# Reordering the layer-norm, transpose and FFN pipeline of the tail, with LayerNorm ring slots released by norm number

A Trainium2 kernel in raw Bass, reviewed for correctness before it was run.

## The reference

~~~python
import numpy as np
import jax
import jax.numpy as jnp
def _softmax(x, axis=-1):
    return jax.nn.softmax(x, axis=axis)
def _gelu(x):
    return jax.nn.gelu(x, approximate=True)
def _silu(x):
    return jax.nn.silu(x)
def _sigmoid(x):
    return jax.nn.sigmoid(x)
def _layernorm(x, axis=-1, eps=1e-05):
    m = jnp.mean(x, axis=axis, keepdims=True)
    v = jnp.var(x, axis=axis, keepdims=True)
    return (x - m) / jnp.sqrt(v + eps)
def _scatter_add(tgt, idx, src, axis=0):
    return tgt.at[idx].add(src)
def _segment_sum(src, seg, n):
    return jax.ops.segment_sum(src, seg, n)
kernel_name = 'mk_seq_postln_d2_jaxref_r8_6aff57'
def setup_inputs(seed: int=0):
    np.random.seed(seed)
    _w = jnp.asarray
    def _L0_attn_setup():
        import jax, jax.numpy as jnp
        import numpy as np
        NF4 = jnp.array([-1.0, -0.6961928009986877, -0.5250730514526367, -0.39491748809814453, -0.28444138169288635, -0.18477343022823334, -0.09105003625154495, 0.0, 0.07958029955625534, 0.16093020141124725, 0.24611230194568634, 0.33791524171829224, 0.44070982933044434, 0.5626170039176941, 0.7229568362236023, 1.0], dtype=jnp.float32)
        BLOCK = 64
        def _dequant(codes, scales):
            w = NF4[codes]
            O, I = w.shape
            w = w.reshape(O, I // BLOCK, BLOCK) * scales[:, :, None]
            return w.reshape(O, I)
        def _lin_lora(x, W, A, B):
            base = jnp.einsum('bsh,oh->bso', x, W)
            lora = jnp.einsum('bsr,or->bso', jnp.einsum('bsh,rh->bsr', x, A), B)
            return base + lora
        H, I, R, BT, S = (512, 1792, 16, 2, 256)
        key = jax.random.key(seed)
        ks = jax.random.split(key, 12)
        x = jax.random.normal(ks[0], (BT, S, H), jnp.float32)
        codes_attn = jax.random.randint(ks[1], (4, H, H), 0, 16, jnp.int32)
        scales_attn = jax.random.uniform(ks[2], (4, H, H // BLOCK), jnp.float32) * 0.02
        codes_gu = jax.random.randint(ks[3], (2, I, H), 0, 16, jnp.int32)
        scales_gu = jax.random.uniform(ks[4], (2, I, H // BLOCK), jnp.float32) * 0.02
        codes_down = jax.random.randint(ks[5], (H, I), 0, 16, jnp.int32)
        scales_down = jax.random.uniform(ks[6], (H, I // BLOCK), jnp.float32) * 0.02
        lora_A_h = jax.random.normal(ks[7], (6, R, H), jnp.float32) * 0.02
        lora_A_down = jax.random.normal(ks[8], (R, I), jnp.float32) * 0.02
        lora_B_attn = jax.random.normal(ks[9], (4, H, R), jnp.float32) * 0.02
        lora_B_gu = jax.random.normal(ks[10], (2, I, R), jnp.float32) * 0.02
        lora_B_down = jax.random.normal(ks[11], (H, R), jnp.float32) * 0.02
        return dict(x=x, codes_attn=codes_attn, scales_attn=scales_attn, codes_gu=codes_gu, scales_gu=scales_gu, codes_down=codes_down, scales_down=scales_down, lora_A_h=lora_A_h, lora_A_down=lora_A_down, lora_B_attn=lora_B_attn, lora_B_gu=lora_B_gu, lora_B_down=lora_B_down)
    _L0_attn_in = _L0_attn_setup()
    def _L0_ffn_setup():
        import jax, jax.numpy as jnp
        import numpy as np
        NF4 = jnp.array([-1.0, -0.6961928009986877, -0.5250730514526367, -0.39491748809814453, -0.28444138169288635, -0.18477343022823334, -0.09105003625154495, 0.0, 0.07958029955625534, 0.16093020141124725, 0.24611230194568634, 0.33791524171829224, 0.44070982933044434, 0.5626170039176941, 0.7229568362236023, 1.0], dtype=jnp.float32)
        BLOCK = 64
        SCALING = 16.0 / 64.0
        key = jax.random.key(seed)
        k0, k1, k2, k3, k4 = jax.random.split(key, 5)
        B, S, D_in, D_out, r = (4, 256, 512, 512, 64)
        x = jax.random.normal(k0, (B, S, D_in), dtype=jnp.float32)
        codes = jax.random.randint(k1, (D_out, D_in), 0, 16, dtype=jnp.int32)
        absmax = jax.random.uniform(k2, (D_out, D_in // BLOCK), minval=0.01, maxval=1.0, dtype=jnp.float32)
        lora_A = jax.random.normal(k3, (r, D_in), dtype=jnp.float32) * 0.02
        lora_B = jax.random.normal(k4, (D_out, r), dtype=jnp.float32) * 0.02
        return {'x': x, 'codes': codes, 'absmax': absmax, 'lora_A': lora_A, 'lora_B': lora_B}
    _L0_ffn_in = _L0_ffn_setup()
    def _L1_attn_setup():
        import jax, jax.numpy as jnp
        import numpy as np
        H = 512
        D = H // 4
        key = jax.random.key(seed)
        k1, k2, k3, k4, k5 = jax.random.split(key, 5)
        x = jax.random.normal(k1, (4, 512, H), dtype=jnp.float32)
        s_in = 1.0 / np.sqrt(H)
        Wqkv = jax.random.normal(k2, (H, 3 * D), dtype=jnp.float32) * s_in
        bqkv = jax.random.normal(k3, (3 * D,), dtype=jnp.float32) * 0.01
        Wo = jax.random.normal(k4, (D, H), dtype=jnp.float32) * (1.0 / np.sqrt(D))
        bo = jax.random.normal(k5, (H,), dtype=jnp.float32) * 0.01
        return {'x': x, 'Wqkv': Wqkv, 'bqkv': bqkv, 'Wo': Wo, 'bo': bo}
    _L1_attn_in = _L1_attn_setup()
    def _L1_ffn_setup():
        import jax, jax.numpy as jnp
        import numpy as np
        BATCH, SEQ, D = (2, 256, 512)
        K, TOPK, RANK = (64, 16, 16)
        ALPHA = 32.0
        SCALING = ALPHA / RANK
        key = jax.random.key(seed)
        k1, k2, k3, k4 = jax.random.split(key, 4)
        x = jax.random.normal(k1, (BATCH, SEQ, D), dtype=jnp.float32)
        A = jax.random.normal(k2, (K, RANK, D), dtype=jnp.float32) * 0.02
        B = jax.random.normal(k3, (K, D, RANK), dtype=jnp.float32) * 0.02
        Wr = jax.random.normal(k4, (K, D), dtype=jnp.float32) * 0.02
        return {'x': x, 'A': A, 'B': B, 'Wr': Wr}
    _L1_ffn_in = _L1_ffn_setup()
    _d = {'L0_attn_x': _L0_attn_in['x'], 'L0_attn_codes_attn': _L0_attn_in['codes_attn'], 'L0_attn_scales_attn': _L0_attn_in['scales_attn'], 'L0_attn_codes_gu': _L0_attn_in['codes_gu'], 'L0_attn_scales_gu': _L0_attn_in['scales_gu'], 'L0_attn_codes_down': _L0_attn_in['codes_down'], 'L0_attn_scales_down': _L0_attn_in['scales_down'], 'L0_attn_lora_A_h': _L0_attn_in['lora_A_h'], 'L0_attn_lora_A_down': _L0_attn_in['lora_A_down'], 'L0_attn_lora_B_attn': _L0_attn_in['lora_B_attn'], 'L0_attn_lora_B_gu': _L0_attn_in['lora_B_gu'], 'L0_attn_lora_B_down': _L0_attn_in['lora_B_down'], 'L0_ffn_codes': _L0_ffn_in['codes'], 'L0_ffn_absmax': _L0_ffn_in['absmax'], 'L0_ffn_lora_A': _L0_ffn_in['lora_A'], 'L0_ffn_lora_B': _L0_ffn_in['lora_B'], 'L1_attn_Wqkv': _L1_attn_in['Wqkv'], 'L1_attn_bqkv': _L1_attn_in['bqkv'], 'L1_attn_Wo': _L1_attn_in['Wo'], 'L1_attn_bo': _L1_attn_in['bo'], 'L1_ffn_A': _L1_ffn_in['A'], 'L1_ffn_B': _L1_ffn_in['B'], 'L1_ffn_Wr': _L1_ffn_in['Wr']}
    _x0 = _d['L0_attn_x']
    _d['L0_attn_x'] = jax.random.normal(jax.random.fold_in(jax.random.key(seed), 1), (2, 512, 512), dtype=_x0.dtype)
    del _x0
    return _d
def reference(L0_attn_x, L0_attn_codes_attn, L0_attn_scales_attn, L0_attn_codes_gu, L0_attn_scales_gu, L0_attn_codes_down, L0_attn_scales_down, L0_attn_lora_A_h, L0_attn_lora_A_down, L0_attn_lora_B_attn, L0_attn_lora_B_gu, L0_attn_lora_B_down, L0_ffn_codes, L0_ffn_absmax, L0_ffn_lora_A, L0_ffn_lora_B, L1_attn_Wqkv, L1_attn_bqkv, L1_attn_Wo, L1_attn_bo, L1_ffn_A, L1_ffn_B, L1_ffn_Wr):
    def _L0_attn_ref(x, codes_attn, scales_attn, codes_gu, scales_gu, codes_down, scales_down, lora_A_h, lora_A_down, lora_B_attn, lora_B_gu, lora_B_down):
        import jax, jax.numpy as jnp
        import numpy as np
        NF4 = jnp.array([-1.0, -0.6961928009986877, -0.5250730514526367, -0.39491748809814453, -0.28444138169288635, -0.18477343022823334, -0.09105003625154495, 0.0, 0.07958029955625534, 0.16093020141124725, 0.24611230194568634, 0.33791524171829224, 0.44070982933044434, 0.5626170039176941, 0.7229568362236023, 1.0], dtype=jnp.float32)
        BLOCK = 64
        def _dequant(codes, scales):
            w = NF4[codes]
            O, I = w.shape
            w = w.reshape(O, I // BLOCK, BLOCK) * scales[:, :, None]
            return w.reshape(O, I)
        def _lin_lora(x, W, A, B):
            base = jnp.einsum('bsh,oh->bso', x, W)
            lora = jnp.einsum('bsr,or->bso', jnp.einsum('bsh,rh->bsr', x, A), B)
            return base + lora
        q = _lin_lora(x, _dequant(codes_attn[0], scales_attn[0]), lora_A_h[0], lora_B_attn[0])
        k = _lin_lora(x, _dequant(codes_attn[1], scales_attn[1]), lora_A_h[1], lora_B_attn[1])
        v = _lin_lora(x, _dequant(codes_attn[2], scales_attn[2]), lora_A_h[2], lora_B_attn[2])
        attn = (q + k + v) / 3.0
        o = _lin_lora(attn, _dequant(codes_attn[3], scales_attn[3]), lora_A_h[3], lora_B_attn[3])
        x1 = x + o
        g = _lin_lora(x1, _dequant(codes_gu[0], scales_gu[0]), lora_A_h[4], lora_B_gu[0])
        u = _lin_lora(x1, _dequant(codes_gu[1], scales_gu[1]), lora_A_h[5], lora_B_gu[1])
        h = jax.nn.silu(g) * u
        d = _lin_lora(h, _dequant(codes_down, scales_down), lora_A_down, lora_B_down)
        return x1 + d
    def _L0_ffn_ref(x, codes, absmax, lora_A, lora_B):
        import jax, jax.numpy as jnp
        import numpy as np
        NF4 = jnp.array([-1.0, -0.6961928009986877, -0.5250730514526367, -0.39491748809814453, -0.28444138169288635, -0.18477343022823334, -0.09105003625154495, 0.0, 0.07958029955625534, 0.16093020141124725, 0.24611230194568634, 0.33791524171829224, 0.44070982933044434, 0.5626170039176941, 0.7229568362236023, 1.0], dtype=jnp.float32)
        BLOCK = 64
        SCALING = 16.0 / 64.0
        D_out, D_in = codes.shape
        W = (NF4[codes].reshape(D_out, D_in // BLOCK, BLOCK) * absmax[:, :, None]).reshape(D_out, D_in)
        base = jnp.einsum('bsd,od->bso', x, W)
        lora = jnp.einsum('bsr,or->bso', jnp.einsum('bsd,rd->bsr', x, lora_A), lora_B) * SCALING
        return base + lora
    def _L1_attn_ref(x, Wqkv, bqkv, Wo, bo):
        import jax, jax.numpy as jnp
        import numpy as np
        H = 512
        D = H // 4
        B, S, C = x.shape
        d = C // 4
        qkv = jnp.einsum('bsc,cf->bsf', x, Wqkv) + bqkv
        qkv = qkv.reshape(B, S, 3, d)
        q, k, v = (qkv[:, :, 0], qkv[:, :, 1], qkv[:, :, 2])
        scale = 1.0 / jnp.sqrt(jnp.float32(d)).astype(x.dtype)
        attn = jnp.einsum('bqd,bkd->bqk', q, k) * scale
        attn = jax.nn.softmax(attn, axis=-1)
        out = jnp.einsum('bqk,bkd->bqd', attn, v)
        return jnp.einsum('bqd,dc->bqc', out, Wo) + bo
    def _L1_ffn_ref(x, A, B, Wr):
        import jax, jax.numpy as jnp
        import numpy as np
        BATCH, SEQ, D = (2, 256, 512)
        K, TOPK, RANK = (64, 16, 16)
        ALPHA = 32.0
        SCALING = ALPHA / RANK
        prefix = x.shape[:-1]
        xf = x.reshape(-1, x.shape[-1])
        N = xf.shape[0]
        scores = xf @ Wr.T
        top_vals, top_idx = jax.lax.top_k(scores, TOPK)
        gates = jax.nn.softmax(top_vals, axis=-1)
        G = jnp.zeros((N, K), xf.dtype).at[jnp.arange(N)[:, None], top_idx].set(gates)
        h = jnp.einsum('nd,krd->nkr', xf, A)
        out = jnp.einsum('nkr,kdr->nd', h * G[:, :, None], B)
        return (out * SCALING).reshape(*prefix, -1)
    x = L0_attn_x
    x = _layernorm(x + _L0_attn_ref(x, L0_attn_codes_attn, L0_attn_scales_attn, L0_attn_codes_gu, L0_attn_scales_gu, L0_attn_codes_down, L0_attn_scales_down, L0_attn_lora_A_h, L0_attn_lora_A_down, L0_attn_lora_B_attn, L0_attn_lora_B_gu, L0_attn_lora_B_down), axis=-1)
    x = _layernorm(x + _L0_ffn_ref(x, L0_ffn_codes, L0_ffn_absmax, L0_ffn_lora_A, L0_ffn_lora_B), axis=-1)
    x = _layernorm(x + _L1_attn_ref(x, L1_attn_Wqkv, L1_attn_bqkv, L1_attn_Wo, L1_attn_bo), axis=-1)
    x = _layernorm(x + _L1_ffn_ref(x, L1_ffn_A, L1_ffn_B, L1_ffn_Wr), axis=-1)
    return x
_drawn_inputs = setup_inputs
def setup_inputs(seed=0):
    import zlib
    import numpy as np
    out = dict(_drawn_inputs(seed))
    spreads = {}
    factors = {'L0_attn_scales_attn': 8.0,
     'L0_attn_scales_gu': 8.0,
     'L0_attn_scales_down': 8.0,
     'L0_attn_lora_A_h': 8.0,
     'L0_attn_lora_A_down': 8.0,
     'L0_attn_lora_B_attn': 8.0,
     'L0_attn_lora_B_gu': 8.0,
     'L0_attn_lora_B_down': 8.0,
     'L0_ffn_lora_A': 8.0,
     'L0_ffn_lora_B': 8.0,
     'L1_attn_bqkv': 5.074,
     'L1_attn_bo': 5.753,
     'L1_ffn_A': 3.037,
     'L1_ffn_B': 3.03,
     'L1_ffn_Wr': 3.456}
    for name, (base, spread) in spreads.items():
        noise = np.random.default_rng([zlib.crc32(name.encode()), seed]).standard_normal(out[name].shape)
        drawn = base * np.exp(spread * noise) if base else spread * noise
        out[name] = jnp.asarray(drawn.astype(out[name].dtype))
    for name, factor in factors.items():
        out[name] = (out[name] * factor).astype(out[name].dtype)
    return out
~~~

## The kernel before

This version passed the check below.

Parts that the change does not touch are left out, as marked.

~~~python
from contextlib import ExitStack
import concourse.bass as bass
from concourse import mybir
P = 128
H = 512
KT = H // P
TOK = 1024
TT = TOK // P
SEQ = 512
NB = TOK // SEQ
TPB = SEQ // P
FF = 1792
NF = FF // P
QB = 64
RANK = 16
FFN_RANK = 64
HD = 128
EXPERTS, TOPK, ERANK = 64, 16, 16
ER = EXPERTS * ERANK
EPC = H // ERANK
LORA_SCALE = 16.0 / 64.0
EXPERT_SCALE = 32.0 / ERANK
EPS = 1e-5
ATTN_SCALE = float(HD) ** -0.5
TAKEN = -3.0e38
# ... lines 26 to 28 left out
ALU = mybir.AluOpType
ACT = mybir.ActivationFunctionType
AX_X = mybir.AxisListType.X
# ... lines 32 to 35 left out
def line(sign, a, b):
    slope = sign * (NF4[b] - NF4[a]) / (b - a)
    return slope, sign * NF4[a] - slope * a
UPPER = [line(1, 8, 9), line(1, 10, 11), line(1, 12, 13), line(1, 14, 15)]
LOWER = [line(-1, 6, 5), line(-1, 4, 3), line(-1, 2, 1), (1.5 * (NF4[0] - NF4[1]), -NF4[0])]
GROUPS = [range(f, f + 2) for f in range(0, NF, 2)]
FFN_AT = {5 + 2 * k: k for k in range(KT)}
def chunk_list():
# ... lines 44 to 46 left out
    for f in range(1, NF):
        chunks += [("g", f + 1), ("u", f + 1)] if f + 1 < NF else []
        chunks += [("d", f)]
        chunks += [("f", FFN_AT[f])] if f in FFN_AT else []
    return chunks
CHUNKS = chunk_list()
NJ = len(CHUNKS)
MERGED = [c for c in CHUNKS if c[0] in "ovdf"]
SPLIT = [c for c in CHUNKS if c[0] not in "qk"]
SCALED = [c for c in CHUNKS if c[0] not in "qkv"]
RING_CODES = 3
RING_W = 3
RING_PLANE = 3
RING_H = 5
RING_GU = 2
RING_LN = 4
def vector_order():
# ... lines 64 to 66 left out
        order.append(("lut", c))
        if j and CHUNKS[j - 1] in SPLIT:
            order.append(("split", CHUNKS[j - 1]))
    for j in range(16):
        lut(CHUNKS[j])
    order.extend(("xsplit", i) for i in range(KT))
    lut(("g", 0))
    order.extend(("m1", i) for i in range(KT))
    order.extend(("xsplit", i) for i in range(KT, 2 * KT))
    lut(("u", 0))
    order.extend(("x1", n) for n in range(3))
    order.append(("bprep", 0))
    lut(("g", 1))
    order.extend(("x1", n) for n in range(3, 6))
    lut(("u", 1))
    order.extend(("x1", n) for n in range(6, 8))
    order.extend(("p", b) for b in range(NB))
    for f in range(NF):
        downs = downs_beside(f)
        ahead = [("g", f + 1), ("u", f + 1)] if 1 <= f < NF - 1 else [None, None]
        for b, c in enumerate(ahead):
            if c:
                lut(c)
            elif f == NF - 1 and b == 0:
                lut(("d", f))
            order.append(("silu", 2 * f + b))
            order.extend(downs[2 * b:2 * b + 1])
            if b and f < NF - 1:
                lut(("d", f))
            if b and f in FFN_AT:
                lut(("f", FFN_AT[f]))
            order.append(("h", 2 * f + b))
            order.extend(downs[2 * b + 1:2 * b + 2])
    order.append(("split", CHUNKS[-1]))
    return order
def downs_beside(f):
    g = f // 2 - 1
    return [("down", g, t) for t in range(4 * (f % 2), 4 * (f % 2) + 4)] if g >= 0 else []
def tensor_order():
    order = []
    for f in range(NF):
        downs = downs_beside(f)
        for b in range(NB):
            order.append(("gate", 2 * f + b))
            order.extend(downs[2 * b:2 * b + 1])
            order.append(("up", 2 * f + b))
            order.extend(downs[2 * b + 1:2 * b + 2])
            if b == 0:
                order.append(("lora", ("d", f)))
            elif f in FFN_AT:
                order.append(("lora", ("f", FFN_AT[f])))
    return order
def tail_order():
    order = []
    gi = len(GROUPS) - 1
    for r in range(TT + 6):
        if r < TT:
            order += [("down", gi, t) for t in range(2 * r, min(2 * r + 2, TT))]
            order.append(("stat", 0, r))
        if 0 <= r - 1 < TT:
            order.append(("norm", 0, r - 1))
        if 0 <= r - 2 < TT:
            order.append(("turn", 0, r - 2))
        if 0 <= r - 3 < TT:
            order.append(("ffn", r - 3))
            order.append(("stat", 1, r - 3))
        if 0 <= r - 4 < TT:
            order.append(("norm", 1, r - 4))
        if 0 <= r - 5 < TT:
            order.append(("turn", 1, r - 5))
    for b in range(NB):
        order += [("qkv", b), ("vturn", b)]
        order += [("s", b, 0), ("s", b, 1), ("pturn", b, 0), ("s", b, 2), ("pturn", b, 1), ("s", b, 3),
                  ("pturn", b, 2), ("pturn", b, 3), ("ot", b)]
        order += [("wo", TPB * b + i) for i in range(TPB)]
    for r in range(TT + 6):
        if 0 <= r - 2 < TT:
            order.append(("turn", 2, r - 2))
        if 0 <= r - 4 < TT:
            order.append(("hturn", r - 4))
        if 0 <= r - 3 < TT:
            order.append(("score", r - 3))
        if 0 <= r - 5 < TT:
            order.append(("stat", 3, r - 5))
        if r < TT:
            order.append(("stat", 2, r))
        if 0 <= r - 1 < TT:
            order.append(("norm", 2, r - 1))
        if 0 <= r - 5 < TT:
            order.append(("norm", 3, r - 5))
        if 0 <= r - 3 < TT:
            order.append(("h", r - 3))
        if 0 <= r - 4 < TT:
            order.append(("mix", r - 4))
    return order
def build(nc, codes, scales, scales_qkv, eye, xT, loA_o, loB_o, loA_qkv, loB_qkv, loA_gu, loB_gu,
          loA_d, loB_d, loA_f, loB_f, w_qkv, b_qkv, w_o, b_o, ex_A, ex_B, w_r, out):
    with ExitStack() as ctx:
        bn6 = ctx.enter_context(nc.sbuf_tensor("bn6", [P, RING_LN, 6], F32))
        mv = ctx.enter_context(nc.sbuf_tensor("mv", [P, RING_LN, 2], F32))
        veps = ctx.enter_context(nc.sbuf_tensor("veps", [P, RING_LN], F32))
        rstd = ctx.enter_context(nc.sbuf_tensor("rstd", [P, RING_LN], F32))
        neg_half = ctx.enter_context(nc.sbuf_tensor("neg_half", [P, 1], F32))
        low_rows = ctx.enter_context(nc.sbuf_tensor("low_rows", [P, 1], F32))
        base = (nc.sbuf_base + 63) // 64 * 64
        def at(name, kb, shape, dt=F32):
            return nc.alloc_sbuf_tensor_at(name, shape, dt, offset=base + int(kb * 1024))
        def sem(name):
            return ctx.enter_context(nc.semaphore(name))
        code = at("code", 0, [P, RING_CODES, 512], I32)
        scale = at("scale", 6, [P, RING_CODES, 512])
        half = at("half", 12, [P, 2, 512])
        halves = at("halves", 16, [P, 2, 2, 512])
        wf = at("wf", 24, [P, RING_W, 512])
        act_f = at("act_f", 30, [P, 2, 512])
        xs = at("xs", 34, [P, KT, TOK])
        x_hi = at("x_hi", 50, [P, KT, TOK], F32R)
        x_lo = at("x_lo", 66, [P, KT, TOK], F32R)
        m1_hi = at("m1_hi", 82, [P, KT, H], F32R)
        m1_lo = at("m1_lo", 90, [P, KT, H], F32R)
        h_hi = at("h_hi", 50, [P, RING_H, TOK], F32R)
        h_lo = at("h_lo", 70, [P, RING_H, TOK], F32R)
        rows = at("rows", 98, [P, TT, H])
        bgu_raw = at("bgu_raw", 98, [P, 2, FF])
        a4_raw = at("a4_raw", 112, [P, KT, P])
        wq_hi = at("wq_hi", 146, [P, KT, H], F32R)
# ... lines 193 to 264 left out
        bank = [ctx.enter_context(nc.psum_tensor(f"bank{i}", [P, 512], F32)) for i in range(8)]
# ... lines 266 to 323 left out
        var_ready = sem("var_ready")
        rstd_ready = sem("rstd_ready")
        norm_done = sem("norm_done")
        turn_ready = sem("turn_ready")
        turnhi_done = sem("turnhi_done")
        turnlo_done = sem("turnlo_done")
        ffn_ready = sem("ffn_ready")
        attn_in = sem("attn_in")
        bo_in = sem("bo_in")
        ea_in = sem("ea_in")
        eb_in = sem("eb_in")
        whi_done = sem("whi_done")
        wlo_done = sem("wlo_done")
        bo_added = sem("bo_added")
        qkv_ready = sem("qkv_ready")
        qkvhi_done = sem("qkvhi_done")
        qklo_done = sem("qklo_done")
        s_ready = sem("s_ready")
        max_done = sem("max_done")
        nmax_done = sem("nmax_done")
        exp_done = sem("exp_done")
        rinv_done = sem("rinv_done")
        oT_ready = sem("oT_ready")
        oThi_done = sem("oThi_done")
        oTlo_done = sem("oTlo_done")
        wo_ready = sem("wo_ready")
        res_done = sem("res_done")
        score_ready = sem("score_ready")
        top_step = sem("top_step")
        gexp_done = sem("gexp_done")
        gate_done = sem("gate_done")
        gsum_done = sem("gsum_done")
        ginv_done = sem("ginv_done")
        hid_ready = sem("hid_ready")
        hg_done = sem("hg_done")
        mix_ready = sem("mix_ready")
        out_done = sem("out_done")
        V, T = vector_order(), tensor_order()
        TAIL = tail_order()
        def split_no(c):
            return SPLIT.index(c) + 1
        def group_of(f):
            return next(i for i, g in enumerate(GROUPS) if f in g)
        def down_bank(gi, t):
            return bank[7] if gi < len(GROUPS) - 1 else bank[7 - t % 2]
        def slot_free_down(f):
            return TT * (group_of(f - RING_H) + 1)
        turn_no = {}
        n = 0
        for x in TAIL:
            if x[0] in ("turn", "vturn", "pturn", "hturn"):
                turn_no[x] = n
                n += 2 if x[0] == "hturn" else 1
        rows_no = {x: i for i, x in enumerate(x for x in TAIL if x[0] in ("ffn", "wo", "mix"))}
        norm_no = {x[1:]: i for i, x in enumerate(x for x in TAIL if x[0] == "norm")}
        stat_no = {x[1:]: i for i, x in enumerate(x for x in TAIL if x[0] == "stat")}
        def rows_free(i):
            x = next(x for x, m in rows_no.items() if m == i - 2)
            if x[0] == "ffn":
                return norm_done, norm_no[(1, x[1])] + 1
            if x[0] == "wo":
                return res_done, x[1] + 1
            return res_done, TT + x[1] + 1
        def dest(c):
            kind, k = c
            if kind == "o":
                return wo_hi[:, k, :], wo_lo[:, k, :]
            if kind == "v":
                return wq_hi[:, k, :], wq_lo[:, k, :]
            if kind in "gu":
                g = "gu".index(kind)
                return gu_hi[:, k % RING_GU, g, :, :], gu_lo[:, k % RING_GU, g, :, :]
            if kind == "d":
                return wd_hi[:, k % RING_H, :], wd_lo[:, k % RING_H, :]
            return wff_hi[:, k, :], wff_lo[:, k, :]
        def shaped(c, w):
            return w.rearrange("p (k o) -> p k o", k=KT) if c[0] in "gu" else w
        def late_weights():
            pieces = []
            for k in range(KT):
                pieces.append((wqkv_raw[:, k, :], wqkv_hi[:, k, :], wqkv_lo[:, k, :], attn_in, 64))
            pieces.append((wout_raw[:, :], wout_hi[:, :], wout_lo[:, :], attn_in, 64))
            for k in range(KT):
                for h in range(ER // 512):
                    cut = slice(h * 512, (h + 1) * 512)
                    pieces.append((ea_raw[:, k, cut], ea_hi[:, k, cut], ea_lo[:, k, cut], ea_in, 16))
            for m in range(ER // P):
                pieces.append((eb_raw[:, m, :], eb_hi[:, m, :], eb_lo[:, m, :], eb_in, 16))
            return pieces
        N_EA, N_ATTN = KT * (ER // 512), KT + 1
        late_at = {x: n for n, x in enumerate([("turn", 0, t) for t in range(3, TT)]
                                              + [("turn", 1, t) for t in range(TT)]
                                              + [("s", b, q) for b in range(NB) for q in range(TPB)])}
        block = ctx.enter_context(nc.Block())
        @block.sync
        def _(sp):
            for j, c in enumerate(CHUNKS):
                s = j % RING_CODES
                if c == ("o", 3):
                    sp.dma_start(xs[:, :, :], xT).then_inc(x_in, 16)
                if c == ("k", 1):
                    sp.dma_start(bgu_raw[:, :, :], loB_gu).then_inc(bgu_in, 16)
                    sp.dma_start(a4_raw[:, :, :], loA_gu).then_inc(a4_in, 16)
                if c == ("k", 2):
                    sp.dma_start(la_d[:, :], loA_d).then_inc(lorad_in, 16)
                    sp.dma_start(lb_d[:, :], loB_d).then_inc(lorad_in, 16)
                if c == ("g", 3):
                    sp.wait_ge(x1_ready, NB * KT)
                    sp.dma_start(la_f[:, :], loA_f).then_inc(loraf_in, 16)
                    sp.dma_start(lb_f[:, :], loB_f).then_inc(loraf_in, 16)
                if j >= RING_CODES:
                    sp.wait_ge(lut_step, 6 * (j - RING_CODES + 1))
                sp.dma_start(code[:, s, :], codes[j]).then_inc(codes_in[s], 16)
# ... lines 437 to 458 left out
            for t in range(TT):
                sp.wait_ge(norm_done, norm_no[(3, t)] + 1)
                sp.dma_start(out[t * P:(t + 1) * P, :], rows[:, t, :]).then_inc(out_done, 16)
            sp.wait_ge(out_done, 16 * TT)
        @block.gpsimd
        def _(pool):
            pool.memset(neg_half[:, :], -0.5).then_inc(neg_half_set, 1)
            mults = 0
            for item in V:
                kind = item[0]
                if kind == "lut":
                    c = item[1]
                    j = CHUNKS.index(c)
                    w = wf[:, j % RING_W, :]
                    pool.wait_ge(lut_step, 6 * (j + 1))
                    if j >= RING_W:
                        before = [x for x in CHUNKS[:j - RING_W + 1] if x in SPLIT]
                        if before:
                            pool.wait_ge(lo_done, split_no(before[-1]))
                        pool.wait_ge(weight_ready, j)
                    pool.tensor_tensor(w, halves[:, j % 2, 0, :], halves[:, j % 2, 1, :],
                                       ALU.subtract).then_inc(diff_done, 1)
                    pool.wait_ge(diff_done, j + 1)
                    done = mult_done if c[0] in "kv" else weight_ready
                    mults += c[0] in "kv"
                    if c in SCALED:
                        i = SCALED.index(c)
                        pool.wait_ge(scale_in[i % RING_CODES], 32 * (i // RING_CODES + 1))
                        pool.tensor_tensor(w, w, scale[:, i % RING_CODES, :], ALU.mult).then_inc(done, 1)
                    else:
                        pool.wait_ge(sqkv_in, 16)
                        wv = w.rearrange("p (b e) -> p b e", e=QB)
                        sv = sc_qkv[:, "qkv".index(c[0]) * KT + c[1], :].unsqueeze(2)
                        pool.tensor_tensor(wv, wv, sv.to_broadcast([P, H // QB, QB]), ALU.mult)\
                            .then_inc(done, 1)
                    if c[0] in "kv":
                        pool.wait_ge(mult_done, mults)
                        pool.wait_ge(weight_ready, j)
                        pool.tensor_tensor(w, w, wf[:, (j - 1) % RING_W, :], ALU.add)\
                            .then_inc(weight_ready, 1)
                elif kind == "split":
                    c = item[1]
                    hi, lo = dest(c)
                    pool.wait_ge(hi_done, split_no(c))
                    w = wf[:, CHUNKS.index(c) % RING_W, :]
                    pool.tensor_tensor(lo, shaped(c, w), hi.bitcast(F32), ALU.subtract).then_inc(lo_done, 1)
                elif kind == "h":
                    n = item[1]
                    f, b = n // NB, n % NB
                    hs = slice(b * SEQ, (b + 1) * SEQ)
                    pool.wait_ge(hhi_done, n + 1)
                    pool.tensor_tensor(h_lo[:, f % RING_H, hs], act_f[:, n % 2, :],
                                       h_hi[:, f % RING_H, hs].bitcast(F32), ALU.subtract).then_inc(hlo_done, 1)
            def late(item):
                if item in late_at:
                    raw, hi, lo, _, _ = late_weights()[late_at[item]]
                    pool.wait_ge(whi_done, late_at[item] + 1)
                    pool.tensor_tensor(lo, raw, hi.bitcast(F32), ALU.subtract).then_inc(wlo_done, 1)
            for item in TAIL:
                if item[0] == "stat":
                    i = stat_no[item[1:]]
                    pool.wait_ge(neg_half_set, 1)
                    pool.wait_ge(var_ready, i + 1)
                    s = i % RING_LN
                    if i >= RING_LN:
                        pool.wait_ge(norm_done, i - RING_LN + 1)
                    pool.tensor_tensor(rstd[:, s:s + 1], veps[:, s:s + 1], neg_half[:, :], ALU.pow)\
                        .then_inc(rstd_ready, 1)
                elif item[0] == "turn" and item[1] == 1:
                    t = item[2]
                    pool.wait_ge(bo_in, 16)
                    pool.wait_ge(turn_ready, turn_no[item] + 1)
                    pool.tensor_tensor(rows[:, t, :], rows[:, t, :], bo_rows[:, :], ALU.add)\
                        .then_inc(bo_added, 1)
                late(item)
        @block.scalar
        def _(act):
            act.dma_start(sc_qkv[:, :, :], scales_qkv).then_inc(sqkv_in, 16)
            act.dma_start(ident[:, :], eye).then_inc(eye_in, 16)
            act.dma_start(la_o[:, :], loA_o).then_inc(lora_in, 16)
            act.dma_start(lb_o[:, :], loB_o).then_inc(lora_in, 16)
            act.dma_start(la_qkv[:, :], loA_qkv).then_inc(lora_in, 16)
            act.dma_start(lb_qkv[:, :], loB_qkv).then_inc(lora_in, 16)
            def copy(dst, src, done):
                nc.scalar.activation(dst, src, ACT.Copy).then_inc(done, 1)
            for item in V:
                kind = item[0]
                if kind == "lut":
                    c = item[1]
                    j = CHUNKS.index(c)
                    src = code[:, j % RING_CODES, :]
                    act.wait_ge(codes_in[j % RING_CODES], 16 * (j // RING_CODES + 1))
                    steps = [(h[2][0], h[2][1] - h[3][1], ACT.Identity) for h in (UPPER, LOWER)]
                    steps += [(h[0][0], h[0][1], ACT.Relu) for h in (UPPER, LOWER)]
                    steps += [(h[1][0], h[1][1], ACT.Identity) for h in (UPPER, LOWER)]
                    for i, (slope, start, func) in enumerate(steps):
                        m = 6 * j + i
                        if m >= RING_PLANE:
                            act.wait_ge(lut_step, m - RING_PLANE + 1)
                        nc.scalar.activation(plane[m % RING_PLANE][:, :], src, func, bias=float(start),
                                             scale=float(slope)).then_inc(plane_ready, 1)
                elif kind == "split":
                    c = item[1]
                    j = CHUNKS.index(c)
                    hi, _ = dest(c)
                    act.wait_ge(weight_ready, j + 1)
                    if c in MERGED:
                        act.wait_ge(lora_added, MERGED.index(c) + 1)
                    if c[0] in "gu" and c[1] == 1:
                        act.wait_ge(lora_ready, 2 * KT)
                    if c[0] in "gu" and c[1] >= RING_GU:
                        act.wait_ge(unit_ready, 2 * (c[1] - RING_GU) + 2)
                    if c[0] == "d" and c[1] == 0:
                        act.wait_ge(m1_ready, KT)
                    if c[0] == "d" and c[1] == RING_H - 1:
                        act.wait_ge(p_ready, NB)
                    if c[0] == "d" and c[1] >= RING_H:
                        act.wait_ge(down_ready, slot_free_down(c[1]))
                    if c[0] == "f":
                        act.wait_ge(down_ready, TT)
                    copy(hi, shaped(c, wf[:, j % RING_W, :]), hi_done)
                elif kind == "xsplit":
# ... lines 581 to 624 left out
            for item in TAIL:
                kind = item[0]
                if kind == "turn":
                    L, t = item[1:]
                    i = turn_no[item]
# ... lines 630 to 696 left out
        def _(pe):
            def product(ps, terms, start=True, stop=True):
                last = None
                for i, (ah, al, bh, bl) in enumerate(terms):
                    for n, (a, b) in enumerate(((ah, bh), (ah, bl), (al, bh))):
                        last = nc.tensor.matmul(ps, a, b, start=start and i == 0 and n == 0,
                                                stop=stop and i == len(terms) - 1 and n == 2)
                return last
            def lora(c):
                i = MERGED.index(c)
# ... lines 707 to 802 left out
            for item in T:
# ... lines 804 to 807 left out
                else:
                    unit(item[1], item[0] == "up")
            def turn(ps, src):
                for k in range(4):
                    last = nc.tensor.transpose(ps[:, k * P:(k + 1) * P], src[:, k * P:(k + 1) * P], ident[:, :])
                return last
            def turn_free(i):
                if i >= 2:
# ... lines 816 to 825 left out
            for item in TAIL:
                kind = item[0]
                if kind == "down":
                    down(item[1], item[2])
                elif kind == "turn":
                    L, t = item[1:]
                    i = turn_no[item]
                    turn_free(i)
                    pe.wait_ge(norm_done, norm_no[(L, t)] + 1)
                    turn(turn_ps[i % 2], rows[:, t, :]).then_inc(turn_ready, 1)
                elif kind == "ffn":
                    t = item[1]
                    rows_wait(rows_no[item])
                    pe.wait_ge(turnlo_done, turn_no[("turn", 0, t)] + 1)
                    pe.wait_ge(turnhi_done, turn_no[("turn", 0, t)] + 1)
                    pe.wait_ge(hi_done, len(SPLIT))
                    pe.wait_ge(lo_done, len(SPLIT))
# ... lines 843 to 846 left out
                elif kind == "qkv":
                    b = item[1]
                    pe.wait_ge(turnlo_done, turn_no[("turn", 1, TPB * b + TPB - 1)] + 1)
                    pe.wait_ge(wlo_done, N_ATTN)
                    pe.wait_ge(down_added, TT * len(GROUPS))
# ... lines 852 to 861 left out
                elif kind == "vturn":
                    b, i = item[1], turn_no[item]
                    turn_free(i)
                    pe.wait_ge(qkvhi_done, 3 * b + 3)
                    turn(turn_ps[i % 2], vT).then_inc(turn_ready, 1)
                elif kind == "s":
                    b, q = item[1:]
# ... lines 869 to 876 left out
                elif kind == "pturn":
# ... lines 878 to 880 left out
                    pe.wait_ge(exp_done, n + 1)
                    turn(turn_ps[i % 2], prob[:, n % 2, :]).then_inc(turn_ready, 1)
                elif kind == "ot":
                    b = item[1]
# ... lines 885 to 901 left out
                elif kind == "score":
                    t = item[1]
                    i = turn_no[("turn", 2, t)]
                    pe.wait_ge(turnhi_done, i + 1)
                    pe.wait_ge(turnlo_done, i + 1)
# ... lines 907 to 928 left out
                elif kind == "hturn":
                    t, i = item[1], turn_no[item]
                    for c in range(2):
                        turn_free(i + c)
                        pe.wait_ge(hg_done, 2 * t + c + 1)
                        turn(turn_ps[(i + c) % 2], hg[:, t % 2, c * 512:(c + 1) * 512]).then_inc(turn_ready, 1)
                elif kind == "mix":
                    t = item[1]
# ... lines 937 to 945 left out
        def _(dve):
# ... lines 947 to 1012 left out
                    for g, b4 in enumerate((bg4, bu4)):
                        nc.vector.scalar_tensor_tensor(b4[:, :], b4[:, :].bitcast(F32), low_rows[:, :],
                                                       bgu_raw[:, g, :], ALU.mult, ALU.add)\
                            .then_inc(bprep_done, 1)
                    low(a4_lo[:, :, :], a4_raw[:, :, :], a4_hi[:, :, :], bprep_done)
                elif kind == "p":
                    b = item[1]
                    tk = slice(b * SEQ, (b + 1) * SEQ)
                    dve.wait_ge(phi_done, b + 1)
                    low(p4[64:128, tk], mm_ps[b][64:128, :], p4[64:128, tk], plo_done)
                elif kind == "h":
                    n = item[1]
                    a = act_f[:, n % 2, :]
                    dve.wait_ge(silu_done, n + 1)
                    dve.wait_ge(unit_ready, n + 1)
                    nc.vector.tensor_tensor(a, a, unit_ps[(2 * n + 1) % 3][:, :], ALU.mult).then_inc(h_done, 1)
                elif kind == "down":
                    gi, t = item[1:]
                    n = gi * TT + t
                    dve.wait_ge(down_ready, n + 1)
                    if gi == 0:
                        dve.wait_ge(bprep_done, 3)
                        nc.vector.tensor_copy(rows[:, t, :], down_bank(gi, t)[:, :]).then_inc(down_added, 1)
                    else:
                        dve.wait_ge(down_added, (gi - 1) * TT + t + 1)
                        nc.vector.tensor_tensor(rows[:, t, :], down_bank(gi, t)[:, :], rows[:, t, :], ALU.add)\
                            .then_inc(down_added, 1)
            for item in TAIL:
                kind = item[0]
                if kind == "down":
                    gi, t = item[1:]
                    n = gi * TT + t
                    dve.wait_ge(down_ready, n + 1)
                    dve.wait_ge(down_added, (gi - 1) * TT + t + 1)
                    nc.vector.tensor_tensor(rows[:, t, :], down_bank(gi, t)[:, :], rows[:, t, :], ALU.add)\
                        .then_inc(down_added, 1)
                elif kind == "stat":
                    L, t = item[1:]
                    i = stat_no[(L, t)]
                    s = i % RING_LN
                    src = rows[:, t, :]
                    if L == 0:
                        dve.wait_ge(down_added, TT * (len(GROUPS) - 1) + t + 1)
                    elif L == 1:
                        dve.wait_ge(ffn_ready, t + 1)
                        src = rows_ps[rows_no[("ffn", t)] % 2][:, :]
                    elif L == 2:
                        dve.wait_ge(res_done, t + 1)
                    else:
                        dve.wait_ge(mix_ready, t + 1)
                        nc.vector.scalar_tensor_tensor(src, rows_ps[rows_no[("mix", t)] % 2][:, :], EXPERT_SCALE,
                                                       src, ALU.mult, ALU.add).then_inc(res_done, 1)
                        dve.wait_ge(res_done, TT + t + 1)
                    nc.vector.bn_stats(bn6[:, s, :], src).then_inc(bn_step, 1)
                    dve.wait_ge(bn_step, 2 * i + 1)
                    if i >= RING_LN:
                        dve.wait_ge(norm_done, i - RING_LN + 1)
                    nc.vector.bn_aggr(mv[:, s, :], bn6[:, s, :]).then_inc(bn_step, 1)
                    dve.wait_ge(bn_step, 2 * i + 2)
                    if i >= RING_LN:
                        dve.wait_ge(rstd_ready, i - RING_LN + 1)
                    nc.vector.tensor_scalar(veps[:, s:s + 1], mv[:, s, 1:2], EPS, None, ALU.add)\
                        .then_inc(var_ready, 1)
                elif kind == "norm":
                    L, t = item[1:]
                    i = norm_no[(L, t)]
                    s = stat_no[(L, t)] % RING_LN
                    src = rows_ps[rows_no[("ffn", t)] % 2][:, :] if L == 1 else rows[:, t, :]
                    dve.wait_ge(rstd_ready, stat_no[(L, t)] + 1)
                    if L == 1:
                        dve.wait_ge(turn_ready, turn_no[("turn", 0, t)] + 1)
                    if L == 3:
                        dve.wait_ge(res_done, TT + t + 1)
                    nc.vector.tensor_scalar(rows[:, t, :], src, mv[:, s, 0:1], rstd[:, s:s + 1],
                                            ALU.subtract, ALU.mult).then_inc(norm_done, 1)
                elif kind == "turn":
                    L, t = item[1:]
                    i = turn_no[item]
                    hi, lo = (xa_hi, xa_lo) if L == 0 else (xb_hi, xb_lo)
                    dve.wait_ge(turnhi_done, i + 1)
                    tk = slice(t * P, (t + 1) * P)
                    low(lo[:, :, tk], turn_ps[i % 2][:, :].rearrange("p (k c) -> p k c", k=KT), hi[:, :, tk],
                        turnlo_done)
                elif kind == "qkv":
                    b = item[1]
                    for m, (hi, lo) in enumerate(((q_hi, q_lo), (k_hi, k_lo))):
                        dve.wait_ge(qkvhi_done, 3 * b + m + 1)
                        nc.vector.scalar_tensor_tensor(lo[:, :], qkv_ps[m][:, :], br_qkv[:, m:m + 1],
                                                       hi[:, :].bitcast(F32), ALU.add, ALU.subtract)\
                            .then_inc(qklo_done, 1)
                elif kind == "vturn":
                    i = turn_no[item]
                    dve.wait_ge(turnhi_done, i + 1)
                    low(v_lo[:, :, :], turn_ps[i % 2][:, :].rearrange("p (k c) -> p k c", k=TPB), v_hi[:, :, :],
                        turnlo_done)
                elif kind == "s":
                    b, q = item[1:]
                    n = TPB * b + q
                    dve.wait_ge(s_ready, n + 1)
                    nc.vector.reduce_max(rmax[:, n:n + 1], s_ps[n % 2][:, :], AX_X).then_inc(max_done, 1)
                    dve.wait_ge(max_done, n + 1)
                    nc.vector.tensor_scalar(nmax[:, n:n + 1], rmax[:, n:n + 1], -ATTN_SCALE, None, ALU.mult)\
                        .then_inc(nmax_done, 1)
                elif kind == "pturn":
                    b, q = item[1:]
                    n, i = TPB * b + q, turn_no[item]
                    dve.wait_ge(exp_done, n + 1)
                    nc.vector.reciprocal(rinv[:, n:n + 1], rsum[:, n:n + 1]).then_inc(rinv_done, 1)
                    dve.wait_ge(turnhi_done, i + 1)
                    cut = slice(q * P, (q + 1) * P)
                    low(pT_lo[:, :, cut], turn_ps[i % 2][:, :].rearrange("p (k c) -> p k c", k=TPB),
                        pT_hi[:, :, cut], turnlo_done)
                elif kind == "ot":
# ... lines 1126 to 1180 left out
def laid_out(a):
    import numpy as np
    def cat(parts):
        return np.ascontiguousarray(np.stack(parts))
    ca, cg, cd, cf = (np.asarray(a[n]) for n in ("L0_attn_codes_attn", "L0_attn_codes_gu", "L0_attn_codes_down",
                                                 "L0_ffn_codes"))
# ... lines 1187 to 1206 left out
    def tiles(m):
        return np.ascontiguousarray(m.reshape(-1, P, m.shape[1]).transpose(1, 0, 2))
    x = np.asarray(a["L0_attn_x"]).reshape(TOK, H)
    Ah, Ad = np.asarray(a["L0_attn_lora_A_h"]), np.asarray(a["L0_attn_lora_A_down"])
# ... lines 1211 to 1218 left out
    A4 = np.tile(np.concatenate([Ah[4], Ah[5]]), (4, 1))
    B4 = [np.tile(np.concatenate(rows), (4, 1)) for rows in ((Bg[0].T, zero), (zero, Bg[1].T))]
# ... lines 1221 to 1235 left out
    )
    return {k: np.ascontiguousarray(v) for k, v in named.items()}
def kernel(**inputs):
    import concourse.bacc as bacc
# ... lines 1240 to 1242 left out
    args = {k: nc.dram_tensor(k, v.shape, mybir.dt.from_np(v.dtype), kind="ExternalInput").ap()
            for k, v in arrays.items()}
    out = nc.dram_tensor("out", (TOK, H), F32, kind="ExternalOutput").ap()
    build(nc, out=out, **args)
    result = run_bass_kernel_spmd(nc, [arrays], core_ids=[0])
    return result.results[0]["out"].reshape(NB, SEQ, H)
~~~

## The change

The change re-pipelines the first tail loop, which overlaps the last down products, LayerNorm 0, the transposes, the FFN and LayerNorm 1. Transposes of tiles normalised in the previous round now come first. The statistics of LayerNorm 1 move one round later, so that the FFN product has time to finish before the vector engine needs it. Since norms no longer run in the same order as stats, the four-slot `mv`/`rstd` ring is now released by `slot_normed(i)`, which looks up the norm that used the slot last.

~~~diff
--- before.py
+++ after.py
@@ -119,22 +119,24 @@
 def tail_order():
     order = []
     gi = len(GROUPS) - 1
     for r in range(TT + 6):
+        if 0 <= r - 2 < TT:
+            order.append(("turn", 0, r - 2))
+        if 0 <= r - 5 < TT:
+            order.append(("turn", 1, r - 5))
         if r < TT:
             order += [("down", gi, t) for t in range(2 * r, min(2 * r + 2, TT))]
+        if 0 <= r - 4 < TT:
+            order.append(("stat", 1, r - 4))
+        if r < TT:
             order.append(("stat", 0, r))
+        if 0 <= r - 4 < TT:
+            order.append(("norm", 1, r - 4))
         if 0 <= r - 1 < TT:
             order.append(("norm", 0, r - 1))
-        if 0 <= r - 2 < TT:
-            order.append(("turn", 0, r - 2))
         if 0 <= r - 3 < TT:
             order.append(("ffn", r - 3))
-            order.append(("stat", 1, r - 3))
-        if 0 <= r - 4 < TT:
-            order.append(("norm", 1, r - 4))
-        if 0 <= r - 5 < TT:
-            order.append(("turn", 1, r - 5))
     for b in range(NB):
         order += [("qkv", b), ("vturn", b)]
         order += [("s", b, 0), ("s", b, 1), ("pturn", b, 0), ("s", b, 2), ("pturn", b, 1), ("s", b, 3),
                   ("pturn", b, 2), ("pturn", b, 3), ("ot", b)]
@@ -376,8 +378,10 @@
                 n += 2 if x[0] == "hturn" else 1
         rows_no = {x: i for i, x in enumerate(x for x in TAIL if x[0] in ("ffn", "wo", "mix"))}
         norm_no = {x[1:]: i for i, x in enumerate(x for x in TAIL if x[0] == "norm")}
         stat_no = {x[1:]: i for i, x in enumerate(x for x in TAIL if x[0] == "stat")}
+        def slot_normed(i):
+            return norm_no[next(x for x, m in stat_no.items() if m == i - RING_LN)] + 1
         def rows_free(i):
             x = next(x for x, m in rows_no.items() if m == i - 2)
             if x[0] == "ffn":
                 return norm_done, norm_no[(1, x[1])] + 1
@@ -520,9 +524,9 @@
                     pool.wait_ge(neg_half_set, 1)
                     pool.wait_ge(var_ready, i + 1)
                     s = i % RING_LN
                     if i >= RING_LN:
-                        pool.wait_ge(norm_done, i - RING_LN + 1)
+                        pool.wait_ge(norm_done, slot_normed(i))
                     pool.tensor_tensor(rstd[:, s:s + 1], veps[:, s:s + 1], neg_half[:, :], ALU.pow)\
                         .then_inc(rstd_ready, 1)
                 elif item[0] == "turn" and item[1] == 1:
                     t = item[2]
@@ -1065,9 +1069,9 @@
                         dve.wait_ge(res_done, TT + t + 1)
                     nc.vector.bn_stats(bn6[:, s, :], src).then_inc(bn_step, 1)
                     dve.wait_ge(bn_step, 2 * i + 1)
                     if i >= RING_LN:
-                        dve.wait_ge(norm_done, i - RING_LN + 1)
+                        dve.wait_ge(norm_done, slot_normed(i))
                     nc.vector.bn_aggr(mv[:, s, :], bn6[:, s, :]).then_inc(bn_step, 1)
                     dve.wait_ge(bn_step, 2 * i + 2)
                     if i >= RING_LN:
                         dve.wait_ge(rstd_ready, i - RING_LN + 1)
~~~

## The check

The check is the build for the chip, then a run in the instruction-level simulator with its race detector on. The run must end, and the outputs must be finite and agree with the reference within bounds. The ways it can end:

A. it passes
B. a data race: two accesses to the same memory (SBUF, PSUM or DRAM) that nothing orders, a PSUM bank conflict among them
C. a semaphore race: a wait that different increments can meet, or an increment or clear that is not ordered with a wait and can change what the wait sees
D. deadlock or hang: instructions wait on each other for ever, whether the build finds the cycle, the simulator stops, or the run times out
E. NaN or inf turns up in an output or on the way
F. wrong values: finite, but they differ from the reference by more than the check allows
G. a read of memory that was never written or still holds another tile's data, or an access out of bounds
H. the build refuses the kernel: no space, an operand or instruction that the hardware rules do not allow, or a check of the builder such as low-precision accumulation
I. the chip stops the program with an error

## The review, before the run

**LayerNorm ring.** New stat order: (0,0) (0,1) (0,2) (0,3) (1,0) (0,4) (1,1) (0,5) (1,2) (0,6) (1,3) (0,7) (1,4)…(1,7). New norm order: (0,0) (0,1) (0,2) (1,0) (0,3) (1,1) (0,4) (1,2) (0,5) (1,3) (0,6) (1,4) (0,7)….
- The orders differ, so the old `i - RING_LN + 1` would be wrong.
- `slot_normed` gives 1, 2, 3, 5, 4, 7, 6, 9, 8, 11, 10, 13 for i = 4..15. Each count is reached on DVE in an earlier round; for example, stat 7 at r=5 needs 5 and round 4 ends with 5.
- For layers 2 and 3 the two orders agree, so the value equals the old one. Safe.

**`bn6` and `veps`.** `bn6` is protected by `bn_step`. `veps` is protected by `rstd_ready`, which Pool increments in stat order. Safe.

**PSUM.**
- `ffn` order is unchanged. `rows_free` for ffn t asks for norm (1,t-2), issued one round earlier. Safe.
- `turn_no` is unchanged: turn (0,r-2) still precedes turn (1,r-5).
- Turn 0 now precedes downs 4–7 on PE, and turn 1 precedes downs 6 and 7. The old order already let turn (0,0) run before downs 6 and 7, and turn (0,1) run before DVE had read them. `turn_ps` is therefore very probably not bank 6 or 7.

**`rows`.** Norm (1,t) waits for `turn_no[("turn", 0, t)] + 1`. Pool's `bo_rows` add waits for the layer-1 turn. Safe.

**Pool order, the place that deserves least trust.** Pool walks `TAIL` in order. It computes every `rstd` and also calls `late(item)`, which waits `pool.wait_ge(whi_done, late_at[item] + 1)`. `late_at` numbers turns (0,3)..(0,7) as 0..4 and turns (1,0)..(1,7) as 5..12. `TAIL` interleaves them: (0,3), (1,0), (0,4), (1,1), (0,5), (1,2)…. So at turn (1,0) Pool waits for `whi_done` ≥ 6, although only two late items have been reached. If the hidden ACT code makes one high part per `late_at` item, the sixth increment belongs to turn (1,2).

Before the change this wait could be met. In round 5 Pool had done stat (0,5) and stat (1,2) before turn (1,0). Norms (0,5) and (1,2) could run, so ACT reached turn (1,2).

After the change round 5 is turn (0,3), turn (1,0), stat (1,1), stat (0,5), norm (1,1), norm (0,4), ffn 2:
- Pool stops at turn (1,0) with `rstd_ready` = 6, from stats 0..5.
- DVE reaches norm (1,1), whose stat number is 6, and waits for `rstd_ready` ≥ 7. It stops with `norm_done` = 5.
- PE reaches turn (0,4) in round 6 and needs `norm_done` ≥ 7. It stops.
- ACT cannot copy turn (0,4). `whi_done` stays at 2, or 3 if ACT takes the late piece before its turn copy.
- Pool needs 6.

Pool waits for ACT, ACT for PE, PE for DVE, and DVE for Pool. As the Trainium skill's "Trainium Architecture — The Big Picture" says, each engine has its own instruction stream and they meet only through semaphores, so nothing lets Pool skip ahead to stat (1,1).

**What could refute this.** The hidden ACT code could produce the late high parts independently of the `late_at` items. That looks unlikely: the table is shared, and its tuples carry the arrival semaphore and count that Pool discards.

**Values.** The arithmetic of each item is untouched, and there are no new dtypes, shapes or buffers, so build refusals, NaN and wrong values are unlikely.

Chances: A 7%, B 3%, C 1%, D 85%, E 0.5%, F 1.5%, G 1%, H 0.5%, I 0.5%.
Forecast: D

## The result

The version deadlocked.

~~~text
DeadlockException: Deadlock detected!
simulate(): machine quiescent with 14 timeline(s) still parked — deadlock:
  core 0 I-1092: parked on SemWait { wait: SyncWait { sync_type: semaphore, id: 162, ant_name: Some("whi_done"), wait_mode: sem_ge_imm, wait_value: Some(6), wait_reg: None }, receive_overhead_ns: 35 }
  core 0 I-1095: parked on DeviceAcquire { device: Engine { engine: Pool, component: WAIT_STAGE }, role: OTHER, parts: DeviceParts { mask: 65535, mode: 0 } }
  core 0 I-2472: parked on SemWait { wait: SyncWait { sync_type: semaphore, id: 154, ant_name: Some("turn_ready"), wait_mode: sem_ge_imm, wait_value: Some(6), wait_reg: None }, receive_overhead_ns: 4 }
  core 0 I-428: parked on SemWait { wait: SyncWait { sync_type: semaphore, id: 162, ant_name: Some("whi_done"), wait_mode: sem_ge_imm, wait_value: Some(13), wait_reg: None }, receive_overhead_ns: 0 }
  core 0 I-4661: parked on DeviceAcquire { device: Engine { engine: PE, component: WAIT_STAGE }, role: OTHER, parts: DeviceParts { mask: 65535, mode: 0 } }
  core 0 I-4661: parked on SemWait { wait: SyncWait { sync_type: semaphore, id: 153, ant_name: Some("norm_done"), wait_mode: sem_ge_imm, wait_value: Some(7), wait_reg: None }, receive_overhead_ns: 29 }
  core 0 I-4662: parked on DeviceAcquire { device: Engine { engine: PE, component: WAIT_STAGE }, role: OTHER, parts: DeviceParts { mask: 65535, mode: 0 } }
  core 0 I-4663: parked on DeviceAcquire { device: Engine { engine: PE, component: WAIT_STAGE }, role: OTHER, parts: DeviceParts { mask: 65535, mode: 0 } }
  core 0 I-4664: parked on DeviceAcquire { device: Engine { engine: PE, component: WAIT_STAGE }, role: OTHER, parts: DeviceParts { mask: 65535, mode: 0 } }
  core 0 I-4666: parked on DeviceAcquire { device: Engine { engine: PE, component: WAIT_STAGE }, role: OTHER, parts: DeviceParts { mask: 65535, mode: 0 } }
  core 0 I-7548: parked on SemWait { wait: SyncWait { sync_type: semaphore, id: 152, ant_name: Some("rstd_ready"), wait_mode: sem_ge_imm, wait_value: Some(7), wait_reg: None }, receive_overhead_ns: 11 }
  Core 0: ACT waits for PE, PE waits for DVE, DVE waits for PL, PL waits for ACT.
  Core 0: ACT is stuck at I-2472 (EventSemaphore, just before kernel.py:547): turn_ready (Sem154) is 5 and must be >= 6. PE I-4664 (Matmult, kernel.py:816) would add 1, but comes 3 instructions after I-4661, where PE is stuck; 44 more instructions would add to it.
[cut]
~~~

## The repair

A later version passed the same check. Against the failing version:

~~~diff
--- before.py
+++ after.py
@@ -409,21 +409,20 @@
             pieces.append((wout_raw[:, :], wout_hi[:, :], wout_lo[:, :], attn_in, 64))
             for k in range(KT):
                 for h in range(ER // 512):
                     cut = slice(h * 512, (h + 1) * 512)
                     pieces.append((ea_raw[:, k, cut], ea_hi[:, k, cut], ea_lo[:, k, cut], ea_in, 16))
             for m in range(ER // P):
                 pieces.append((eb_raw[:, m, :], eb_hi[:, m, :], eb_lo[:, m, :], eb_in, 16))
             return pieces
         N_EA, N_ATTN = KT * (ER // 512), KT + 1
-        late_at = {x: n for n, x in enumerate([("turn", 0, t) for t in range(3, TT)]
-                                              + [("turn", 1, t) for t in range(TT)]
-                                              + [("s", b, q) for b in range(NB) for q in range(TPB)])}
+        late_at = {x: n for n, x in enumerate(
+            x for x in TAIL if x[0] == "s" or x[0] == "turn" and (x[1] == 1 or x[1] == 0 and x[2] >= 3))}
         block = ctx.enter_context(nc.Block())
         @block.sync
         def _(sp):
             for j, c in enumerate(CHUNKS):
                 s = j % RING_CODES
                 if c == ("o", 3):
                     sp.dma_start(xs[:, :, :], xT).then_inc(x_in, 16)
                 if c == ("k", 1):
                     sp.dma_start(bgu_raw[:, :, :], loB_gu).then_inc(bgu_in, 16)
~~~

## Why

**The fault.** `late_at` numbers the late weight pieces by layer: turns (0,3) to (0,7) get 0 to 4, and turns (1,0) to (1,7) get 5 to 12. `TAIL` interleaves the layers: (0,3), (1,0), (0,4), (1,1), (0,5), (1,2). Pool waits by number at each of these items it reaches: `pool.wait_ge(whi_done, late_at[item] + 1)`. At turn (1,0), the second late item in `TAIL`, that is `whi_done` ≥ 6.

If ACT makes one increment per late item in `TAIL` order (its lines are left out), the sixth comes at turn (1,2). That turn needs norm (1,2), which needs Pool's `rstd` for stat (1,2). Pool must therefore have passed stat (1,2) before it reaches turn (1,0).

The old order met this. Round 5 held stat (0,5), turn (0,3), stat (1,2) and then turn (1,0), so Pool had given nine `rstd_ready` increments by then. The change moves stat (1,2) to round 6 and puts the turns at the head of each round.

**Where each engine stands, in its own code order.**
- Pool: in round 5, turn (1,0) comes before stat (1,1). Stats 0 to 5 are behind it, so `rstd_ready` is 6. It stands at `whi_done` ≥ 6 (wait_value 6 in the message).
- DVE: norm (1,1) has stat number 6, so it waits for `rstd_ready` ≥ 7. It comes before norm (0,4), and five norms are behind it.
- PE: round 6 opens with turn (0,4). Norm (0,4) is norm number 6, so PE waits for `norm_done` ≥ 7.
- ACT: turn (0,4) is turn number 5, so it waits for `turn_ready` ≥ 6. The five turns before it are done, and the message gives 5. `TAIL` makes 50 turn increments in all. Less these five and the one at I-4664, 44 remain, as the message says.

Pool's missing increments lie at or after ACT's turn (0,4). ACT's next needs PE's turn (0,4). PE's needs norm (0,4), behind norm (1,1) on DVE. DVE's needs stat (1,1), behind turn (1,0) on Pool. This is the cycle the tool prints: "ACT waits for PE, PE waits for DVE, DVE waits for PL, PL waits for ACT."

**The repair.** The only hunk rebuilds `late_at` by enumerating the late items as they stand in `TAIL`. Turn (1,0) becomes number 1, and Pool waits for `whi_done` ≥ 2. ACT had already passed turn (1,0) when the failing run stopped, so by the same reading of its hidden lines that count had been reached. On that reading, each of Pool's waits at a late item now asks for the increment made at the same item, not a later one.

This cures the fault. The new item order and `slot_normed` are both kept, and the version passes. `slot_normed` had no part in the deadlock: none of the four waits in the cycle uses it. The hunk also changes which piece is split at which item; the first five late items now carry the `N_ATTN` = 5 attention pieces.

**What stays open.** ACT's late branch is left out, and the shown text prints no value of `whi_done`, so 2 or 3 is inferred. The waiter on `whi_done` ≥ 13 is in code not shown. By the count above, either half of the move alone (turns first, or layer 1 stats a round later) would already put stat (1,2) behind turn (1,0) on Pool. Not run.

## On a chip

It would hang on a chip as well, because each engine runs its own instruction stream in order and these four semaphore waits can never be met. This rests on the code's order and on the Trainium skill's page "Debugging Trainium Hangs", which names an unsatisfiable set of semaphore waits as a cause of hangs; no chip run is shown.

## The review in hindsight

The deciding step was setting the numbering of `late_at` against the order in which Pool walks `TAIL`: "So at turn (1,0) Pool waits for `whi_done` ≥ 6, although only two late items have been reached." The review then asked why the old order survived, and followed the new one to a stop on all four engines. The waits it gave for Pool (6), DVE (7) and PE (7), and ACT stopped at turn (0,4), are those in the message. It also marked the assumption this rests on, the hidden ACT code, as such.

One side remark is inexact: "For layers 2 and 3 the two orders agree, so the value equals the old one." At i = 16 the lookup reaches back to stat 12, which is (1,4) with norm number 11, so `slot_normed` gives 12 where the old formula gave 13. That is the right value for the slot, and it has no bearing on the deadlock.

## What to carry to other kernels

When a shared work list is reordered, look for tables that number its items by a separate rule and feed a counting wait. A wait for number n at an item that stands earlier than n in the list asks for increments made at later items, and it holds only while nothing those items need lies behind the wait on the same engine. Derive such numbers from the list itself, as the repair does. After any reorder, walk each engine's queue and check that no wait needs, directly or through other engines, work queued behind it.
